# Macaron block: mixture-of-experts FFN, grouped-query rotary attention, second mixture-of-experts FFN

A Trainium2 kernel in raw Bass, and a series of changes to it. Each change is traced through the code, then its result is given.

Each FFN phase walks four batches of 512 tokens: LayerNorm on DVE and Pool, a router with top-2 gating, eight experts on PE with Silu on ACT, and DVE multiplies that build the weighted sum. The attention phase takes 16 steps (4 key/value groups by 4 batches) of four query heads: ACT copies a projection out, Pool (or DVE at the start) rotates it, PE computes scores, and DVE and ACT form the softmax. Most operands are split into a rounded lead part, written by ACT, and a rest, written by DVE or Pool, so that PE sums three products per term. Buffers are short rings (`rot`, `sm`, `pr`, `pt`, `kh`, `s_ring`), and within a phase every hand-over between engines is a count on a named semaphore such as `sum_done`, `qh_done`, `ql_done` or `z_done`. Loops over the middle trips are hardware loops, with the first trip, and mostly the last, peeled.

## The inputs

The reference program's inputs, by name, type and shape:

~~~text
L0_attn_x: float32 [4, 512, 256]
L0_attn_wq: float32 [2048, 256]
L0_attn_wk: float32 [512, 256]
L0_attn_wv: float32 [512, 256]
L0_attn_wo: float32 [256, 2048]
L0_attn_key_weights: float32 [16]
L0_ffn_router_w: float32 [256, 8]
L0_ffn_router_b: float32 [8]
L0_ffn_expert_w: float32 [8, 256, 256]
L0_ffn_expert_b: float32 [8, 256]
L0_ffn_proj_w: float32 [256, 256]
L0_ffn_proj_b: float32 [256]
L0_ffn_norm_w: float32 [256]
~~~

## The kernel

This version passes the check below. Parts that the changes do not touch are left out, as marked.

~~~python
from contextlib import ExitStack
import numpy as np
import concourse.bass as bass
from concourse import mybir
F32 = mybir.dt.float32
F32R = mybir.dt.float32r
U32 = mybir.dt.uint32
ALU = mybir.AluOpType
ACT = mybir.ActivationFunctionType
P = 128
D = 256
C = D // P
BATCH, SEQ = 4, 512
TOKENS = BATCH * SEQ
TILES = TOKENS // P
BT = SEQ // P
HEADS, KV, HD = 16, 4, 128
G = HEADS // KV
NR = G + 1
E = 8
LN_EPS = 1e-5
RMS_EPS = 1e-6
QKV = (G + 2) * HD
GW = C * QKV + G * D
COLS = C * E + C * D + E * C
ROWS = 2 * D + 2 * E + HEADS
BIG = 1e30
ROPE_BASE = 10000.0
# ... lines 29 to 34 left out
def ffn_phase(nc, tag, d, shared, step_sems, passed, first, split, out):
    x, ident, z, zh, zl, e_raw, wa_hi, wa_lo, cosT, sinT, ga, gb, gc, vT = shared
    raw_done, vt_done, wb_in, swap_in = step_sems
    with ExitStack() as ctx:
        def sb(name, shape, dt=F32):
            return ctx.enter_context(nc.sbuf_tensor(f"{tag}_{name}", shape, dt))
        def ps(name, shape):
            return ctx.enter_context(nc.psum_tensor(f"{tag}_{name}", shape, F32))
        def sem(name):
            return ctx.enter_context(nc.semaphore(f"{tag}_{name}"))
# ... lines 45 to 100 left out
        RING = len(ex_ps)
# ... lines 102 to 104 left out
        SUMS = (1, 2, 3, 5, 7)
        ACC = C * len(SUMS)
        PAIRS = C * 2
        GATE = 20
        LAST = BATCH - 1
        J0 = 0 if first else 1
        def block_of(j):
            return j - BATCH if isinstance(j, int) and j >= BATCH else j
# ... lines 113 to 116 left out
            def load_group(i):
                sp.dma_start(a_raw[:], d["attn_w"][bass.ds(i, 1)].rearrange("o p n -> (o p) n")).then_inc(a_in, 16)
# ... lines 119 to 170 left out
        def _(pool):
# ... lines 172 to 175 left out
            pool.tensor_tensor(warm[:, 1], warm[:, 0], mhalf[:], ALU.pow).then_inc(half_set, 1)
            def rstd(j):
                pool.wait_ge(ln_var, j - J0 + 1)
                pool.tensor_tensor(rs[:], ve[:], mhalf[:], ALU.pow).then_inc(rstd_done, 1)
# ... lines 180 to 194 left out
            def add_rows(i):
                pool.wait_ge(xn_done, BT * i + BT)
                xb = x[:, bass.ds(i * BT, BT), :]
                pool.tensor_tensor(xb, xb, y[:], ALU.add).then_inc(x_done, 1)
            def body(i, prev, more):
                if more or first:
                    rstd(i + 1)
# ... lines 202 to 236 left out
        def _(dve):
            dve.sem_inc(mult_done, MULT0)
            def norm_stats(j):
                b, k = block_of(j), (j - J0) * BT
                if isinstance(j, int) and j >= BATCH:
                    dve.wait_ge(x_done, X0 + b + 1)
                for t in range(BT):
                    dve.bn_stats(st[:, t, :], x[:, bass.ds(b * BT + t, 1), :]).then_inc(ln_stats, 1)
                dve.wait_ge(ln_stats, k + BT).then_inc(passed, 1)
                for t in range(BT):
                    dve.bn_aggr(mv[:, t, :], st[:, t, :]).then_inc(ln_aggr, 1)
                dve.wait_ge(ln_aggr, k + BT)
                dve.tensor_scalar(ve[:], mv[:, :, 1], LN_EPS, None, ALU.add).then_inc(ln_var, 1)
            def norm_rows(j):
                b = block_of(j)
                dve.wait_ge(rstd_done, j - J0 + 1)
                if isinstance(j, int) and j > BATCH:
                    dve.wait_ge(tz_done, C * j)
                elif not isinstance(j, int) or j > 0:
                    dve.wait_ge(zres_done, j)
                for t in range(BT):
                    dve.tensor_scalar(z[:, t, :], x[:, bass.ds(b * BT + t, 1), :], mv[:, t, 0:1], rs[:, t:t + 1],
                                      ALU.subtract, ALU.mult).then_inc(z_done, 1)
            def z_rest(j):
                for c in range(C):
                    dve.wait_ge(zhi_done, C * (j - J0) + c + 1)
                    to = bass.ds(block_of(j) * SEQ, SEQ)
                    dve.tensor_tensor(zl[:, c, to], t_ps[c][:], zh[:, c, to].bitcast(F32), ALU.subtract).then_inc(zlo_done, 1)
            def gating(j):
                g = GATE * j
# ... lines 267 to 275 left out
                dve.wait_ge(gate, g + 6)
                dve.tensor_tensor(gap[:].unsqueeze(2), top[:, :, 0:1], top[:, :, 1:2], ALU.subtract).then_inc(gap_done, 1)
                for t in range(BT):
                    dve.max_index(topi[:, t, :], top[:, t, :], lg[:, t, :]).then_inc(gate, 1)
# ... lines 280 to 296 left out
                dve.tensor_copy(fw[:, :, 0:E], full_hi[:].bitcast(F32)).then_inc(gate, 1)
                dve.tensor_tensor(fw[:, :, E:2 * E], full[:], full_hi[:].bitcast(F32), ALU.subtract).then_inc(fw_done, 1)
            def expert_rest(e):
                dve.wait_ge(e_hi_done, e + 1)
                dve.tensor_tensor(e_lo[:, e, :], e_raw[:, e, :], e_hi[:, e, :].bitcast(F32), ALU.subtract).then_inc(e_lo_done, 1)
            def sum_rest(i):
                for f in range(C):
                    dve.wait_ge(chi_done, C * i + f + 1)
                    dve.tensor_tensor(cl[:, f, :], acc[:, f, :], ch[:, f, :].bitcast(F32), ALU.subtract).then_inc(clo_done, 1)
            def add_residual(i, u):
                if u == 0:
                    dve.wait_ge(x_done, X0 + i)
                    dve.wait_ge(zres_done, i + 1)
                dve.wait_ge(y_done, 2 * i + u + 1)
                dve.tensor_tensor(y[:, 2 * u:2 * u + 2, :], w_ps[u][:].rearrange("p (t d) -> p t d", t=2),
                                  zres[:, bass.ds((i % 2) * BT + 2 * u, 2), :], ALU.add).then_inc(yadd_done, 1)
            def mean_square(i):
                dve.wait_ge(sq_done, BT * i + BT)
                dve.tensor_scalar(ms[:], ss[:], 1.0 / D, RMS_EPS, ALU.mult, ALU.add).then_inc(rms, 1)
            def scale_rows(i):
                dve.wait_ge(rr_done, i + 1)
                for t in range(BT):
                    dve.scalar_tensor_tensor(out=y[:, t, :], in0=y[:, t, :], scalar=rr[:, t:t + 1], in1=n_w,
                                             op0=ALU.mult, op1=ALU.mult).then_inc(xn_done, 1)
            def group_rest(i, half):
                part = slice(half * GW // 2, (half + 1) * GW // 2)
                dve.wait_ge(a_hi_done, 2 * i + half + 1)
                dve.tensor_tensor(a_lo[:, part], a_raw[:, part], a_hi[:, part].bitcast(F32), ALU.subtract).then_inc(a_lo_done, 1)
            def body(i, prev, more):
                if not prev:
                    norm_stats(i + 1)
                gating(i)
                if prev:
                    sum_rest(i - 1)
                    if more or first:
                        norm_stats(i + 1)
                    add_residual(i - 1, 0)
                    add_residual(i - 1, 1)
                else:
                    norm_rows(i + 1)
                    expert_rest(4)
                    expert_rest(5)
                group_at = (E - 2, E - 1) if more else (2, 3)
                for e in range(E):
                    for f in range(C):
                        n = C * e + f
                        dve.wait_ge(silu_done, SILU0 + C * E * i + n + 1)
                        if f == 0:
                            dve.wait_ge(sel_done, E * i + e + 1)
                        if e in (3, 4, 5, 7):
                            dve.wait_ge(acc_done, ACC * i + C * (3 if e == 7 else e - 3) + f + 1)
                        if e == 6:
                            dve.wait_ge(pair_done, PAIRS * i + f + 1)
                        to = acc[:, f, :] if e == 0 else u_ring[n % 4][:]
                        dve.tensor_tensor(to, s_ring[n % 4][:], w_ps[e % 2][:], ALU.mult).then_inc(mult_done, 1)
                    if e == 0 and prev:
                        mean_square(i - 1)
                    if e == 0 and prev and (more or first):
                        norm_rows(i + 1)
                    if e == 0 and not prev:
                        expert_rest(6)
                        expert_rest(7)
                        dve.wait_ge(e_hi_done, E + 1)
                        dve.tensor_tensor(p_lo[:], p_raw, p_hi[:].bitcast(F32), ALU.subtract).then_inc(p_split, 1)
                    if e == 2 and prev:
                        scale_rows(i - 1)
                    if e == 4 and (more or first):
                        z_rest(i + 1)
                    if e in (5, 7):
                        dve.wait_ge(mult_done, MULT0 + C * E * i + C * e + C)
                        for f in range(C):
                            even, odd = u_ring[(C * (e - 1) + f) % 4], u_ring[(C * e + f) % 4]
                            dve.tensor_tensor(odd[:], odd[:], even[:], ALU.add).then_inc(pair_done, 1)
                    if first and e in group_at:
                        group_rest(i, group_at.index(e))
                if not more:
                    dve.wait_ge(pair_done, PAIRS * i + PAIRS)
                    dve.wait_ge(acc_done, ACC * i + ACC - C)
                    for f in range(C):
                        dve.tensor_tensor(acc[:, f, :], acc[:, f, :], u_ring[(C * (E - 1) + f) % 4][:], ALU.add).then_inc(acc_done, 1)
            if not first:
                expert_rest(0)
            dve.memset(fw[:], 0.0).then_inc(setup, 1)
            dve.memset(r_hl[:].bitcast(F32), 0.0).then_inc(setup, 1)
# ... lines 381 to 388 left out
            dve.wait_ge(r_split, 2)
            dve.tensor_tensor(r_hl[:, :, E:2 * E], r_raw, r_hl[:, :, 0:E].bitcast(F32), ALU.subtract).then_inc(r_split, 1)
            if first:
                norm_rows(0)
# ... lines 393 to 431 left out
        def _(act):
            act.sem_inc(silu_done, SILU0)
            def z_lead(j):
                for c in range(C):
                    act.wait_ge(tz_done, C * (j - J0) + c + 1)
                    act.activation(zh[:, c, bass.ds(block_of(j) * SEQ, SEQ)], t_ps[c][:], ACT.Copy).then_inc(zhi_done, 1)
            def logits_out(j):
                act.wait_ge(rout_done, j + 1)
                act.activation(rT[:], t_ps[0][0:2 * E, :], ACT.Copy).then_inc(rT_done, 1)
            def half_tanh(j):
                act.wait_ge(gap_done, j + 1)
                act.activation(th[:], gap[:], ACT.Tanh, scale=0.5).then_inc(tanh_done, 1)
            def weights_out(j):
                act.wait_ge(tw_done, j + 1)
                act.activation(wT[:], t_ps[0][0:2 * E, :], ACT.Copy).then_inc(wT_done, 1)
            def expert_lead(e):
                if first:
                    act.wait_ge(e_in[e], 16)
                act.activation(e_hi[:, e, :], e_raw[:, e, :], ACT.Copy).then_inc(e_hi_done, 1)
            def silu(i, e, chunks=range(C)):
                for f in chunks:
                    n = C * e + f
                    act.wait_ge(ex_done, C * E * i + n + 1)
                    act.wait_ge(mult_done, C * E * i + n + 1)
                    act.activation(s_ring[n % 4][:], ex_ps[n % RING][:], ACT.Silu,
                                   bias=e_bias[:, n:n + 1]).then_inc(silu_done, 1)
            def sum_lead(i):
                for f in range(C):
                    act.wait_ge(acc_done, ACC * i + ACC - C + f + 1)
                    act.activation(ch[:, f, :], acc[:, f, :], ACT.Copy).then_inc(chi_done, 1)
            def squares(i):
                for t in range(BT):
                    act.wait_ge(yadd_done, 2 * i + t // 2 + 1)
                    act.activation(sq[:, t, :], y[:, t, :], ACT.Square, accum_out=ss[:, t:t + 1]).then_inc(sq_done, 1)
            def group_lead(i, half):
# ... lines 467 to 470 left out
                part = slice(half * GW // 2, (half + 1) * GW // 2)
                act.activation(a_hi[:, part], a_raw[:, part], ACT.Copy).then_inc(a_hi_done, 1)
            def step_out(k):
                act.wait_ge(ex_done, C * E * BATCH + k + 1)
                if k < NR:
                    if k == 0:
                        act.wait_ge(a_lo_done, C * KV)
                    act.activation(raw[k], ex_ps[k % RING][:], ACT.Copy).then_inc(raw_done, 1)
                else:
                    act.activation(vT[:], ex_ps[k % RING][:], ACT.Copy).then_inc(vt_done, 1)
            def body(i, prev, more):
                if first or prev:
                    logits_out(i)
                silu(i, 0)
                if not (first or prev):
                    logits_out(i)
                silu(i, 1, (0,))
                if prev:
                    silu(i, 1, (1,))
                    half_tanh(i)
                    sum_lead(i - 1)
                    weights_out(i)
                    squares(i - 1)
                else:
                    half_tanh(i)
                    silu(i, 1, (1,))
                    expert_lead(4)
                    expert_lead(5)
                    weights_out(i)
                    expert_lead(6)
                    expert_lead(7)
                    act.activation(p_hi[:], p_raw, ACT.Copy).then_inc(e_hi_done, 1)
                group_at = (E - 3, E - 2) if more else (2, 3)
                for e in range(2, E):
                    silu(i, e)
                    if e == 4 and (more or first):
                        z_lead(i + 1)
                    if first and e in group_at:
                        group_lead(i, group_at.index(e))
            if not first:
                expert_lead(0)
            act.wait_ge(half_set, 2)
            act.activation(warm[:, 2], warm[:, 0], ACT.Silu).then_inc(half_set, 1)
            if first:
                z_lead(0)
            for e in range(0 if first else 1, E // 2):
                expert_lead(e)
            act.wait_ge(cols_in, 16)
            body(0, False, True)
# ... lines 520 to 532 left out
        def _(pe):
# ... lines 534 to 541 left out
            def router(j):
                if first or not (isinstance(j, int) and j == 0):
                    pe.wait_ge(zlo_done, C * (j - J0) + C)
                b = bass.ds(j * SEQ, SEQ)
                for c in range(C):
                    pe.matmul(t_ps[0][:], r_hl[:, c, :], zh[:, c, b], start=(c == 0), stop=False)
                    r = pe.matmul(t_ps[0][:], r_h0[:, c, :], zl[:, c, b], start=False, stop=(c == C - 1))
                r.then_inc(rout_done, 1)
            def logits_back(j):
                pe.wait_ge(rT_done, j + 1).then_inc(passed, 1)
                for t in range(BT):
                    r = pe.transpose(t_ps[1][:, t * 2 * E:(t + 1) * 2 * E], rT[:, t * P:(t + 1) * P], ident[0:2 * E, 0:2 * E])
                r.then_inc(tb_done, 1)
            def weights_T(j):
                pe.wait_ge(fw_done, j + 1)
                for t in range(BT):
                    r = pe.transpose(t_ps[0][:, t * P:(t + 1) * P], fw[:, t, :], ident[:])
                r.then_inc(tw_done, 1)
            def expert(i, e):
                if isinstance(i, int) and i == 0:
                    pe.wait_ge(e_lo_done, e + 1)
                for f in range(C):
                    n = C * e + f
                    pe.wait_ge(silu_done, C * E * i + n + 1)
                    bank = ex_ps[n % RING][:]
                    b = bass.ds(i * SEQ, SEQ)
                    for c in range(C):
                        w = slice(c * D + f * P, c * D + (f + 1) * P)
                        pe.matmul(bank, e_hi[:, e, w], zh[:, c, b], start=(c == 0), stop=False)
                        pe.matmul(bank, e_hi[:, e, w], zl[:, c, b], start=False, stop=False)
                        r = pe.matmul(bank, e_lo[:, e, w], zh[:, c, b], start=False, stop=(c == C - 1))
                    r.then_inc(ex_done, 1)
            def select(i, e, prev):
                if e == 0:
                    pe.wait_ge(wT_done, i + 1)
                if e < 2 and prev:
                    pe.wait_ge(yadd_done, 2 * (i - 1) + e + 1)
                if e >= 2:
                    pe.wait_ge(mult_done, MULT0 + C * E * i + C * (e - 1))
                pe.matmul(w_ps[e % 2][:], pick[:, e, :], wT[:], start=True, stop=True).then_inc(sel_done, 1)
            def project(i):
                if isinstance(i, int) and i == LAST:
                    pe.wait_ge(mult_done, MULT0 + C * E * BATCH)
                pe.wait_ge(clo_done, C * i + C)
                for u in range(2):
                    for t in range(2):
                        tok = slice((2 * u + t) * P, (2 * u + t + 1) * P)
                        o = w_ps[u][:, t * D:(t + 1) * D]
                        for f in range(C):
                            pe.matmul(o, ch[:, f, tok], p_hi[:, f, :], start=(f == 0), stop=False)
                            pe.matmul(o, ch[:, f, tok], p_lo[:, f, :], start=False, stop=False)
                            r = pe.matmul(o, cl[:, f, tok], p_hi[:, f, :], start=False, stop=(f == C - 1))
                    r.then_inc(y_done, 1)
# ... lines 595 to 606 left out
            def body(i, prev, more):
                if first or prev:
                    router(i)
                    expert(i, 0)
                    logits_back(i)
                    expert(i, 1)
                else:
                    expert(i, 0)
                    pe.wait_ge(r_split, 3)
                    router(i)
                    expert(i, 1)
                    logits_back(i)
                expert(i, 2)
                weights_T(i)
                if prev:
                    project(i - 1)
                else:
                    pe.wait_ge(pick_done, 1)
                select(i, 0, prev)
                expert(i, 3)
                select(i, 1, prev)
                if more or first:
                    transpose_z(i + 1)
                select(i, 2, prev)
                expert(i, 4)
                select(i, 3, prev)
                expert(i, 5)
                select(i, 4, prev)
                expert(i, 6)
                select(i, 5, prev)
                select(i, 6, prev)
                expert(i, 7)
                select(i, 7, prev)
            if first:
                pe.wait_ge(ident_in, 16)
                transpose_z(0)
                pe.wait_ge(r_split, 3)
            body(0, False, True)
            pe.wait_ge(p_split, 1)
            with pe.Fori(1, LAST) as i:
                body(i, True, True)
# ... lines 648 to 659 left out
def attention_phase(nc, d, shared, step_sems, passed, split):
# ... lines 661 to 663 left out
    with ExitStack() as ctx:
        def sb(name, shape, dt=F32):
            return ctx.enter_context(nc.sbuf_tensor(f"at_{name}", shape, dt))
        def ps(name, shape):
            return ctx.enter_context(nc.psum_tensor(f"at_{name}", shape, F32))
        def sem(name):
            return ctx.enter_context(nc.semaphore(f"at_{name}"))
        STEPS = KV * BATCH
        OFF = [P * (i * (i + 1) // 2) for i in range(BT)]
        TRI = OFF[-1] + BT * P
        QT = (3, 2, 0, 1)
        FILL = (((0, 0, 4 * P),), ((1, 0, 3 * P), (3, 3 * P, P)), ((2, 0, 2 * P),))
        NF = len(FILL)
        FCOL, FLEN = (0, SEQ, 2 * SEQ), (SEQ, SEQ, 2 * P)
# ... lines 678 to 696 left out
        PLACE = {3: (0, 0), 2: (1, 0), 0: (1, 3 * P), 1: (2, 0)}
# ... lines 698 to 706 left out
        NORMS = ((0, BATCH - 2, pj), (1, BATCH - 1, pj), (2, 0, sc[:2]))
        EARLY = 3
# ... lines 709 to 712 left out
        BANK = {K: 0, Q0: 1, V: 0, Q1: 1, VT: 0, Q2: 1, Q3: 1}
        OUT_BANK = (1, 0)
        QFILL = (K, Q0, Q1, Q2, Q3)
        NEXT = (Q1, V, "W0", "W1", Q2, Q3, "K", "Q0", VT)
        BEFORE = 3
        FULL, BASE = len(NEXT), BEFORE + len(NEXT) - 2
        TAIL = BASE + FULL * (STEPS - 3)
# ... lines 720 to 737 left out
        def _(sp):
# ... lines 739 to 746 left out
            FIRST, LATER = slice(0, 2 * HD), slice(2 * HD, QKV)
# ... lines 748 to 774 left out
        def _(pool):
            def rest(s, r):
                pool.wait_ge(qh_done, NR * s + r + 1)
                to, lead = ((kl, kh) if r == 0 else (ql, qh))
                k = bass.ds(s % 2, 1) if r == 0 else slice(r - 1, r)
                pool.tensor_tensor(to[:, k, :], rot[r % 2][:].unsqueeze(1), lead[:, k, :].bitcast(F32),
                                   ALU.subtract).then_inc(ql_done, 1)
            def rotate(s, r):
                if r >= 2:
                    pool.wait_ge(ql_done, NR * s + r - 1)
                elif not (isinstance(s, int) and s == 0):
                    pool.wait_ge(ql_done, NR * s)
                pool.wait_ge(raw_done, NR * s + r + 1)
                pool.tensor_tensor(rot[r % 2][:], raw[r], cosT[:], ALU.mult)
                pool.wait_ge(swap_in[r], 32 * s + 32)
                pool.tensor_tensor(swap[r], swap[r], sinT[:], ALU.mult).then_inc(sin_done, 1)
                pool.wait_ge(sin_done, NR * s + r + 1)
                if isinstance(s, int) and s == 0 and r == EARLY:
                    pool.wait_ge(qh_done, EARLY)
                pool.tensor_tensor(rot[r % 2][:], rot[r % 2][:], swap[r], ALU.add).then_inc(sum_done, 1)
            def rstd(k):
                pool.wait_ge(ln_var, k + 1)
                pool.tensor_tensor(rs[:, k], ve[:, k], mhalf[:], ALU.pow).then_inc(rstd_done, 1)
            def rope(s):
                rotate(s, 0)
                for r in range(1, NR):
                    rest(s, r - 1)
                    rotate(s, r)
            pool.memset(mhalf[:], -0.5).then_inc(half_set, 1)
            pool.wait_ge(half_set, 1)
            pool.sem_inc(sin_done, EARLY)
            rotate(0, EARLY)
            pool.wait_ge(ql_done, EARLY)
            for r in range(EARLY + 1, NR):
                rest(0, r - 1)
                rotate(0, r)
            rstd(0)
            rstd(1)
            with pool.Fori(1, STEPS) as s:
                rest(s - 1, NR - 1)
                rope(s)
            rest(STEPS - 1, NR - 1)
            rstd(2)
        @block.vector
        def _(dve):
            dve.sem_inc(wa_in, WA0)
            dve.sem_inc(lo_done, LO0)
            dve.sem_inc(ol_done, OL0)
            def norm_stats(k, b, banks):
                if k == 2:
                    dve.wait_ge(xu_done, 2 * (STEPS - BATCH + b + 1))
                for t in range(BT):
                    dve.bn_stats(st[:, t, :], x[:, b * BT + t, :]).then_inc(ln_stats, 1)
                dve.wait_ge(ln_stats, k * BT + BT)
                for t in range(BT):
                    dve.bn_aggr(mv[:, k, t, :], st[:, t, :]).then_inc(ln_aggr, 1)
                dve.wait_ge(ln_aggr, k * BT + BT)
                dve.tensor_scalar(ve[:, k], mv[:, k, :, 1], LN_EPS, None, ALU.add).then_inc(ln_var, 1)
            def norm_rows(k, b, banks):
                dve.wait_ge(rstd_done, k + 1)
                if k == 1:
                    dve.wait_ge(tz_done, C)
                for t in range(BT):
                    dve.tensor_scalar(z[:, t, :], x[:, b * BT + t, :], mv[:, k, t, 0:1], rs[:, k, t:t + 1],
                                      ALU.subtract, ALU.mult).then_inc(z_done, 1)
            def z_rest(k, b, banks):
                for c in range(C):
                    dve.wait_ge(zhi_done, C * k + c + 1)
                    to = slice(b * SEQ, (b + 1) * SEQ)
                    dve.tensor_tensor(zl[:, c, to], banks[c][:], zh[:, c, to].bitcast(F32), ALU.subtract).then_inc(zlo_done, 1)
            def mask_min(n, h):
                for k, i in enumerate(QT):
                    bank, col = PLACE[i]
                    if k == 0 and not (isinstance(n, int) and n < 2):
                        dve.wait_ge(ex_done, BT * (n - 1)).then_inc(passed, 1)
                    if col == 0:
                        dve.wait_ge(sc_ready, 3 * n + bank + 1).then_inc(passed, 1)
                    w = (i + 1) * P
                    dve.tensor_tensor_reduce(out=sm[h % 2][:, OFF[i]:OFF[i] + w], in0=sc[bank][:, col:col + w],
                                             in1=mask[:, SEQ - w:SEQ], scale=1.0, scalar=3e38, op0=ALU.add, op1=ALU.min,
                                             accum_out=low[h % 2][:, i:i + 1]).then_inc(mx_done, 1)
            def normalise(n, h):
                dve.wait_ge(ex_done, BT * n + BT)
                dve.reciprocal(inv[h % 2][:], tot[h % 2][:]).then_inc(inv_done, 1)
                dve.wait_ge(inv_done, n + 1)
                for i in range(BT):
                    a = pr[h % 2][:, OFF[i]:OFF[i] + (i + 1) * P]
                    dve.tensor_scalar(a, a, inv[h % 2][:, i:i + 1], None, ALU.mult).then_inc(nm_done, 1)
            def prob_rest(n, h, k):
                dve.wait_ge(hi_done, NF * n + k + 1)
                cols = slice(FCOL[k], FCOL[k] + FLEN[k])
                dve.tensor_tensor(ptl[h % 2][:, cols], pt[(NF * h + k) % 2][:, 0:FLEN[k]], pth[h % 2][:, cols].bitcast(F32),
                                  ALU.subtract).then_inc(lo_done, 1)
            def out_rest(n, h):
                dve.wait_ge(oh_done, n + 1)
                dve.tensor_tensor(ol[:, h, :], o_ps[:], oh[:, h, :].bitcast(F32), ALU.subtract).then_inc(ol_done, 1)
            def value_rest(s):
                dve.wait_ge(vh_done, s + 1)
                dve.tensor_tensor(vl[:].rearrange("p t d -> p (t d)"), pj[BANK[VT]][:],
                                  vh[:].rearrange("p t d -> p (t d)").bitcast(F32), ALU.subtract).then_inc(vl_done, 1)
            def add_output(s, part=0):
                for u in range(2):
                    dve.wait_ge(pj_ready, out_fill(s, u) + 2 * part)
                    xb = x[:, bass.ds((s % BATCH) * BT + 2 * u, 2), :]
                    dve.tensor_tensor(xb, pj[OUT_BANK[u]][:].rearrange("p (t d) -> p t d", t=2), xb, ALU.add).then_inc(xu_done, 1)
            def step(s, first, last):
                for h in range(G):
                    n = G * s + h
                    h1, h2 = (h + 1) % G, (h + 2) % G
                    more1, more2 = not last or h + 1 < G, not last or h + 2 < G
                    if more2:
                        mask_min(n + 2, h2)
                    if more1:
                        prob_rest(n + 1, h1, 0)
                        prob_rest(n + 1, h1, 1)
                    if first and h < 2:
                        norm_rows(*NORMS[h])
                    if last and h == 2:
                        norm_rows(*NORMS[2])
                    if more2:
                        normalise(n + 2, h2)
                    if h == 0 and not first:
                        add_output(s - 1)
                    if last and h == 0:
                        norm_stats(*NORMS[2])
                    if h == G - 1 and last:
                        add_output(s)
                    out_rest(n, h)
                    if h == G - 1 and not last:
                        value_rest(s + 1)
                    if more1:
                        prob_rest(n + 1, h1, 2)
                    if first and h < 2:
                        z_rest(*NORMS[h])
                    if last and h == 2:
                        z_rest(*NORMS[2])
            def early_cos(r):
                dve.wait_ge(raw_done, r + 1)
                dve.tensor_tensor(rot[r % 2][:], raw[r], cosT[:], ALU.mult).then_inc(early, 1)
            def early_sum(r):
                dve.wait_ge(swap_in[r], 32)
                dve.tensor_tensor(swap[r], swap[r], sinT[:], ALU.mult).then_inc(early, 1)
                dve.wait_ge(early, 2 * r + 2)
                dve.tensor_tensor(rot[r % 2][:], rot[r % 2][:], swap[r], ALU.add).then_inc(sum_done, 1)
            def early_rest(r):
                to, lead = (kl[:, 0, :], kh[:, 0, :]) if r == 0 else (ql[:, r - 1, :], qh[:, r - 1, :])
                dve.wait_ge(qh_done, r + 1)
                dve.tensor_tensor(to, rot[r % 2][:], lead.bitcast(F32), ALU.subtract).then_inc(ql_done, 1)
            early_cos(0)
            early_sum(0)
            early_cos(1)
            early_sum(1)
            early_rest(0)
            early_rest(1)
            dve.wait_ge(ql_done, 1)
            early_cos(2)
            early_sum(2)
            early_rest(2)
            dve.wait_ge(mask_in, 16)
            mask_min(0, 0)
            norm_stats(*NORMS[0])
            normalise(0, 0)
            mask_min(1, 1)
            prob_rest(0, 0, 0)
            prob_rest(0, 0, 1)
            norm_stats(*NORMS[1])
            normalise(1, 1)
            prob_rest(0, 0, 2)
            value_rest(0)
            step(0, True, False)
            with dve.Fori(1, STEPS - 1) as s:
                step(s, False, False)
            step(STEPS - 1, False, True)
            add_output(STEPS - 1, 1)
        @block.scalar
        def _(act):
            def z_lead(k, b, banks):
                for c in range(C):
                    act.wait_ge(tz_done, C * k + c + 1)
                    act.activation(zh[:, c, b * SEQ:(b + 1) * SEQ], banks[c][:], ACT.Copy).then_inc(zhi_done, 1)
            def raw_out(s, r):
                if not (isinstance(s, int) and s == 0):
                    act.wait_ge(sum_done, NR * (s - 1) + r + 1)
                act.wait_ge(pj_ready, proj_fill(s, QFILL[r]))
                act.activation(raw[r], pj[BANK[QFILL[r]]][:], ACT.Copy).then_inc(raw_done, 1)
            def rotated_lead(s, r):
                act.wait_ge(sum_done, NR * s + r + 1)
                to = kh[:, bass.ds(s % 2, 1), :] if r == 0 else qh[:, r - 1:r, :]
                act.activation(to, rot[r % 2][:].unsqueeze(1), ACT.Copy).then_inc(qh_done, 1)
            def value_out(s):
                act.wait_ge(pj_ready, proj_fill(s, V))
                act.activation(vT[:], pj[BANK[V]][:], ACT.Copy).then_inc(vt_done, 1)
            def value_lead(s):
                act.wait_ge(pj_ready, proj_fill(s, VT))
                act.activation(vh[:].rearrange("p t d -> p (t d)"), pj[BANK[VT]][:], ACT.Copy).then_inc(vh_done, 1)
            def exps(n, h, tiles=QT):
                for i in tiles:
                    k = QT.index(i)
                    act.wait_ge(mx_done, BT * n + k + 1)
                    if k == 0 and not (isinstance(n, int) and n < 2):
                        act.wait_ge(pt_ready, NF * (n - 1))
                    cols = slice(OFF[i], OFF[i] + (i + 1) * P)
                    act.activation(pr[h % 2][:, cols], sm[h % 2][:, cols], ACT.Exp, bias=low[h % 2][:, i:i + 1],
                                   scale=-1.0, accum_out=tot[h % 2][:, i:i + 1]).then_inc(ex_done, 1)
            def prob_lead(n, h, k):
                act.wait_ge(pt_ready, NF * n + k + 1)
                cols = slice(FCOL[k], FCOL[k] + FLEN[k])
                act.activation(pth[h % 2][:, cols], pt[(NF * h + k) % 2][:, 0:FLEN[k]], ACT.Copy).then_inc(hi_done, 1)
            def out_lead(n, h):
                act.wait_ge(o_ready, n + 1)
                act.activation(oh[:, h, :], o_ps[:], ACT.Copy).then_inc(oh_done, 1)
            def step(s, first, ahead):
                for h in range(G):
                    n = G * s + h
                    h1, h2 = (h + 1) % G, (h + 2) % G
                    more1, more2 = ahead or h + 1 < G, ahead or h + 2 < G
                    if more2:
                        exps(n + 2, h2, QT[:1])
                    if more1:
                        prob_lead(n + 1, h1, 0)
                    if more2:
                        exps(n + 2, h2, QT[1:2])
                    if more1:
                        prob_lead(n + 1, h1, 1)
                    if h == 0 and ahead:
                        raw_out(s + 1, 2)
                        value_out(s + 1)
                    if more2:
                        exps(n + 2, h2, QT[2:])
                    if h in (1, 2) and ahead:
                        raw_out(s + 1, h + 2)
                    if h == G - 1 and ahead == 2:
                        raw_out(s + 2, 0)
                        raw_out(s + 2, 1)
                    if h == 0 and ahead:
                        rotated_lead(s + 1, 0)
                    if h == 0 and ahead and not first:
                        rotated_lead(s + 1, 1)
                    out_lead(n, h)
                    if h == G - 1 and ahead:
                        value_lead(s + 1)
                    if more1:
                        prob_lead(n + 1, h1, 2)
                    if h > 0 and ahead:
                        rotated_lead(s + 1, h + 1)
                    if first and h < 2:
                        z_lead(*NORMS[h])
                    if first and h == 0:
                        rotated_lead(s + 1, 1)
                    if not ahead and h == 2:
                        z_lead(*NORMS[2])
            act.wait_ge(half_set, 1)
            act.activation(warm[:], mhalf[:], ACT.Exp).then_inc(half_set, 1)
            rotated_lead(0, 0)
            rotated_lead(0, 1)
            raw_out(1, 0)
            raw_out(1, 1)
            rotated_lead(0, 2)
            rotated_lead(0, 3)
            exps(0, 0)
            value_lead(0)
            prob_lead(0, 0, 0)
            prob_lead(0, 0, 1)
            rotated_lead(0, 4)
            exps(1, 1)
            prob_lead(0, 0, 2)
            step(0, True, 2)
            with act.Fori(1, STEPS - 2) as s:
                step(s, False, 2)
            step(STEPS - 2, False, 1)
            step(STEPS - 1, False, 0)
        @block.tensor
        def _(pe):
            def transpose_z(k, b, banks):
                pe.wait_ge(z_done, BT * k + BT)
                if k == 0:
# ... lines 1051 to 1059 left out
            def project(s, fill, col):
                b = bass.ds((s % BATCH) * SEQ, SEQ)
                (hi, lo), col = (wa, col) if col < 2 * HD else (wb, col - 2 * HD)
                w = slice(col, col + HD)
                bank = pj[BANK[fill]][:]
                for c in range(C):
                    pe.matmul(bank, hi[:, c, w], zh[:, c, b], start=(c == 0), stop=False)
                    pe.matmul(bank, hi[:, c, w], zl[:, c, b], start=False, stop=False)
                    r = pe.matmul(bank, lo[:, c, w], zh[:, c, b], start=False, stop=(c == C - 1))
                r.then_inc(pj_ready, 1)
# ... lines 1070 to 1098 left out
            def scores(n, s, h):
                pe.wait_ge(ql_done, NR * s + h + 2)
                key_row = bass.ds(s % 2, 1)
                for i in QT:
# ... lines 1103 to 1113 left out
            def transpose_p(n, h, fills):
                for k in fills:
                    if k == 0:
                        pe.wait_ge(nm_done, BT * n + BT)
                    pe.wait_ge(lo_done, NF * n + k + 1)
                    for kt, col, _ in FILL[k]:
                        for i in range(kt, BT):
# ... lines 1121 to 1123 left out
            def weigh(n, s, h):
# ... lines 1125 to 1127 left out
                for k in range(NF):
                    pe.wait_ge(lo_done, LO0 + NF * n + k + 1)
                    for kt, col, w in FILL[k]:
                        o = o_ps[:, kt * P:SEQ]
# ... lines 1132 to 1137 left out
            def output(s, heads=range(G)):
                pe.wait_ge(wo_in, 32 * (s // BATCH) + 32)
                pe.wait_ge(ol_done, OL0 + G * s + heads[-1] + 1)
                for u in range(2):
                    if isinstance(s, int) and s == STEPS - 1:
                        pe.wait_ge(xu_done, 2 * (s if heads[0] else s - 1) + u + 1)
                    elif isinstance(s, int) and s == STEPS - 2:
                        if u == 0:
# ... lines 1146 to 1159 left out
                    r.then_inc(pj_ready, 1)
            def step(s, first, ahead):
                for h in range(G):
                    n = G * s + h
                    h1, h2 = (h + 1) % G, (h + 2) % G
                    more1, more2 = ahead or h + 1 < G, ahead or h + 2 < G
                    if more2:
                        scores(n + 2, s if h + 2 < G else s + 1, h2)
                    if more1:
                        transpose_p(n + 1, h1, (0, 1))
                    if h == 0:
                        if ahead:
                            query(s + 1, 1)
                            value(s + 1)
                        if not first:
                            output(s - 1)
                    elif h < G - 1 and ahead:
                        if first:
                            pe.wait_ge(zlo_done, C * h)
                        query(s + 1, h + 1)
                    elif ahead == 2:
                        key(s + 2)
                        query(s + 2, 0)
                    elif h == G - 1 and not ahead:
                        output(s, range(G - 1))
                    weigh(n, s, h)
                    if h == G - 1 and ahead:
                        value_T(s + 1, ahead == 2)
                    if more1:
                        transpose_p(n + 1, h1, (2,))
                    if first and h < 2:
                        transpose_z(*NORMS[h])
                    if not ahead and h == 2:
                        transpose_z(*NORMS[2])
# ... lines 1194 to 1205 left out
def macaron_kernel(nc, d, out):
    with ExitStack() as ctx:
        shared = [ctx.enter_context(nc.sbuf_tensor(name, shape, dt)) for name, shape, dt in (
# ... lines 1209 to 1222 left out
        step_sems = [ctx.enter_context(nc.semaphore(n)) for n in
# ... lines 1224 to 1226 left out
        passed = ctx.enter_context(nc.semaphore("passed"))
        split = nc.dram_tensor("attn_split", [KV, 2, P, GW], F32, kind="Internal").ap()
# ... lines 1229 to 1248 left out
def kernel(**inputs):
# ... lines 1250 to 1272 left out
    d = {k: nc.dram_tensor(f"in_{k}", v.shape, mybir.dt.from_np(v.dtype), kind="ExternalInput").ap() for k, v in arrays.items()}
    out = nc.dram_tensor("out_x", (TOKENS, D), F32, kind="ExternalOutput").ap()
# ... lines 1275 to 1278 left out
~~~

## The check

Each version is built for the chip and then run in the instruction-level simulator with its race detector on. The run must end, and the outputs must be finite and agree with the reference within bounds. A version can fail by a data race (a PSUM bank conflict among them), a semaphore race, a deadlock, NaN or inf, wrong values, a read of memory that it has not written, or a refusal by the build. The simulator fills memory that was never written with NaN and refuses most reads of bytes that still belong to an earlier tile.

## Change 1, to the kernel above

~~~diff
--- before.py
+++ after.py
@@ -323,19 +323,19 @@
                 dve.wait_ge(a_hi_done, 2 * i + half + 1)
                 dve.tensor_tensor(a_lo[:, part], a_raw[:, part], a_hi[:, part].bitcast(F32), ALU.subtract).then_inc(a_lo_done, 1)
             def body(i, prev, more):
-                if not prev:
-                    norm_stats(i + 1)
                 gating(i)
                 if prev:
                     sum_rest(i - 1)
-                    if more or first:
-                        norm_stats(i + 1)
+                else:
+                    for e in range(E // 2, E):
+                        expert_rest(e)
+                    dve.wait_ge(e_hi_done, E + 1)
+                    dve.tensor_tensor(p_lo[:], p_raw, p_hi[:].bitcast(F32), ALU.subtract).then_inc(p_split, 1)
+                if more or first:
+                    norm_stats(i + 1)
+                if prev:
                     add_residual(i - 1, 0)
                     add_residual(i - 1, 1)
-                else:
-                    norm_rows(i + 1)
-                    expert_rest(4)
-                    expert_rest(5)
                 group_at = (E - 2, E - 1) if more else (2, 3)
                 for e in range(E):
                     for f in range(C):
@@ -351,13 +351,8 @@
                         dve.tensor_tensor(to, s_ring[n % 4][:], w_ps[e % 2][:], ALU.mult).then_inc(mult_done, 1)
                     if e == 0 and prev:
                         mean_square(i - 1)
-                    if e == 0 and prev and (more or first):
+                    if e == 0 and (more or first):
                         norm_rows(i + 1)
-                    if e == 0 and not prev:
-                        expert_rest(6)
-                        expert_rest(7)
-                        dve.wait_ge(e_hi_done, E + 1)
-                        dve.tensor_tensor(p_lo[:], p_raw, p_hi[:].bitcast(F32), ALU.subtract).then_inc(p_split, 1)
                     if e == 2 and prev:
                         scale_rows(i - 1)
                     if e == 4 and (more or first):
@@ -616,13 +611,16 @@
                     router(i)
                     expert(i, 1)
                     logits_back(i)
-                expert(i, 2)
+                if prev:
+                    expert(i, 2)
                 weights_T(i)
                 if prev:
                     project(i - 1)
                 else:
                     pe.wait_ge(pick_done, 1)
                 select(i, 0, prev)
+                if not prev:
+                    expert(i, 2)
                 expert(i, 3)
                 select(i, 1, prev)
                 if more or first:
@@ -804,12 +802,11 @@
             pool.wait_ge(half_set, 1)
             pool.sem_inc(sin_done, EARLY)
             rotate(0, EARLY)
-            pool.wait_ge(ql_done, EARLY)
+            rstd(0)
+            rstd(1)
             for r in range(EARLY + 1, NR):
                 rest(0, r - 1)
                 rotate(0, r)
-            rstd(0)
-            rstd(1)
             with pool.Fori(1, STEPS) as s:
                 rest(s - 1, NR - 1)
                 rope(s)
@@ -887,16 +884,12 @@
                     if more1:
                         prob_rest(n + 1, h1, 0)
                         prob_rest(n + 1, h1, 1)
-                    if first and h < 2:
-                        norm_rows(*NORMS[h])
-                    if last and h == 2:
-                        norm_rows(*NORMS[2])
+                    if first and h == 0:
+                        norm_rows(*NORMS[0])
                     if more2:
                         normalise(n + 2, h2)
                     if h == 0 and not first:
                         add_output(s - 1)
-                    if last and h == 0:
-                        norm_stats(*NORMS[2])
                     if h == G - 1 and last:
                         add_output(s)
                     out_rest(n, h)
@@ -906,6 +899,11 @@
                         prob_rest(n + 1, h1, 2)
                     if first and h < 2:
                         z_rest(*NORMS[h])
+                        if h == 0:
+                            norm_rows(*NORMS[1])
+                    if last and h == 1:
+                        norm_stats(*NORMS[2])
+                        norm_rows(*NORMS[2])
                     if last and h == 2:
                         z_rest(*NORMS[2])
             def early_cos(r):
@@ -1007,8 +1005,8 @@
                         raw_out(s + 2, 0)
                         raw_out(s + 2, 1)
                     if h == 0 and ahead:
-                        rotated_lead(s + 1, 0)
-                    if h == 0 and ahead and not first:
+                        if not first:
+                            rotated_lead(s + 1, 0)
                         rotated_lead(s + 1, 1)
                     out_lead(n, h)
                     if h == G - 1 and ahead:
@@ -1019,8 +1017,6 @@
                         rotated_lead(s + 1, h + 1)
                     if first and h < 2:
                         z_lead(*NORMS[h])
-                    if first and h == 0:
-                        rotated_lead(s + 1, 1)
                     if not ahead and h == 2:
                         z_lead(*NORMS[2])
             act.wait_ge(half_set, 1)
@@ -1038,6 +1034,7 @@
             rotated_lead(0, 4)
             exps(1, 1)
             prob_lead(0, 0, 2)
+            rotated_lead(1, 0)
             step(0, True, 2)
             with act.Fori(1, STEPS - 2) as s:
                 step(s, False, 2)
~~~

The first FFN body defers `norm_stats`, `norm_rows` and `expert(i, 2)`, and the attention phase reorders `rstd`, norms and `rotated_lead`, dropping Pool's `ql_done` wait. Two things are to be checked: whether `early_rest(2)` is complete before `rest(0, EARLY)` raises `ql_done`, and whether everything that `rotated_lead(1, 0)` waits for before `step(0, True, 2)` can finish without a later ACT instruction.

DVE issues `early_rest(2)`, which raises `ql_done` to 3, then `mask_min(1, 1)`, then `norm_stats(*NORMS[1])`. `mask_min(1, 1)` waits for `sc_ready` at 4 to 6, and the `scores` call behind those counts opens with `pe.wait_ge(ql_done, NR * s + h + 2)`, here 3. Pool's `rstd(1)` waits for `ln_var` at 2, which only the second `norm_stats` supplies. So `rest(0, EARLY)` raises `ql_done` to 4 after DVE's third increment and after PE's wait for it.

`rotated_lead(1, 0)` waits for `sum_done` at 6, from Pool's `rotate(1, 0)`. Ahead of it `rest(0, 4)` needs `qh_done` at 5, from `rotated_lead(0, 4)`. `rotate(1, 0)` needs `raw_done` at 6, five from `step_out` and one from `raw_out(1, 0)`, and `swap_in[0]` at 64, a DMA count.

`rstd(1)` needs DVE past `normalise(0, 0)` and `prob_rest(0, 0, 1)`, fed by `exps(0, 0)` and `prob_lead(0, 0, 1)`, both issued above `rotated_lead(0, 4)`. Every ACT instruction in this chain precedes `rotated_lead(1, 0)`.

Verdict: it passes the check.

Result: the version passed the check.

## Change 2, to the kernel above

~~~diff
--- before.py
+++ after.py
@@ -448,8 +448,8 @@
                 if first:
                     act.wait_ge(e_in[e], 16)
                 act.activation(e_hi[:, e, :], e_raw[:, e, :], ACT.Copy).then_inc(e_hi_done, 1)
-            def silu(i, e, chunks=range(C)):
-                for f in chunks:
+            def silu(i, e):
+                for f in range(C):
                     n = C * e + f
                     act.wait_ge(ex_done, C * E * i + n + 1)
                     act.wait_ge(mult_done, C * E * i + n + 1)
@@ -484,22 +484,17 @@
                 silu(i, 0)
                 if not (first or prev):
                     logits_out(i)
-                silu(i, 1, (0,))
+                silu(i, 1)
+                half_tanh(i)
                 if prev:
-                    silu(i, 1, (1,))
-                    half_tanh(i)
                     sum_lead(i - 1)
-                    weights_out(i)
+                else:
+                    for e in range(E // 2, E):
+                        expert_lead(e)
+                    act.activation(p_hi[:], p_raw, ACT.Copy).then_inc(e_hi_done, 1)
+                weights_out(i)
+                if prev:
                     squares(i - 1)
-                else:
-                    half_tanh(i)
-                    silu(i, 1, (1,))
-                    expert_lead(4)
-                    expert_lead(5)
-                    weights_out(i)
-                    expert_lead(6)
-                    expert_lead(7)
-                    act.activation(p_hi[:], p_raw, ACT.Copy).then_inc(e_hi_done, 1)
                 group_at = (E - 3, E - 2) if more else (2, 3)
                 for e in range(2, E):
                     silu(i, e)
~~~

In the FFN's ACT body, `silu(i, 1)` runs whole before `half_tanh`, and in the first body `expert_lead` 4 to 7 and `p_hi` come before `weights_out`. Two things are to be checked: whether `silu(i, 1)` can complete without anything that follows `half_tanh`, and whether `e_hi_done` still reaches each count that `expert_rest` and `p_lo` wait for without DVE and ACT blocking each other.

`silu(0, 1)` covers n = 2 and 3, each waiting for `ex_done` and `mult_done` at n + 1. The experts behind `ex_done` need `silu_done` at 3 and 4, met by `SILU0` alone, and `e_lo_done` at 2, which chunk 0 already needed above `half_tanh`. The first multiply waits for `sel_done`, hence for `wT_done` from `weights_out(0)`. The kernel before the change already issued both chunks above `weights_out`, so `MULT0` alone covers `mult_done` at 4. Nothing below `half_tanh` is needed. With `prev` true, the ACT order is unaltered.

`expert_lead(4)` to `expert_lead(7)` and `p_hi` raise `e_hi_done` to 5, 6, 7, 8 and 9. `expert_rest(e)` waits for e + 1, and `p_lo` for `E + 1` = 9. These five ACT instructions wait at most for the DMA counts `e_in[e]`.

ACT's next wait, `tw_done` in `weights_out(0)`, follows `weights_T(0)`, which needs `fw_done`; `gating(0)` raises that above `expert_rest(4)`. When DVE reaches `expert_rest(6)`, its counts already stand, so no wait closes a circle.

Verdict: it passes the check.

Result: the version passed the check.

## Change 3, on top of change 1

~~~diff
--- before.py
+++ after.py
@@ -443,8 +443,8 @@
                 if first:
                     act.wait_ge(e_in[e], 16)
                 act.activation(e_hi[:, e, :], e_raw[:, e, :], ACT.Copy).then_inc(e_hi_done, 1)
-            def silu(i, e, chunks=range(C)):
-                for f in chunks:
+            def silu(i, e):
+                for f in range(C):
                     n = C * e + f
                     act.wait_ge(ex_done, C * E * i + n + 1)
                     act.wait_ge(mult_done, C * E * i + n + 1)
@@ -479,22 +479,17 @@
                 silu(i, 0)
                 if not (first or prev):
                     logits_out(i)
-                silu(i, 1, (0,))
+                silu(i, 1)
+                half_tanh(i)
                 if prev:
-                    silu(i, 1, (1,))
-                    half_tanh(i)
                     sum_lead(i - 1)
-                    weights_out(i)
+                else:
+                    for e in range(E // 2, E):
+                        expert_lead(e)
+                    act.activation(p_hi[:], p_raw, ACT.Copy).then_inc(e_hi_done, 1)
+                weights_out(i)
+                if prev:
                     squares(i - 1)
-                else:
-                    half_tanh(i)
-                    silu(i, 1, (1,))
-                    expert_lead(4)
-                    expert_lead(5)
-                    weights_out(i)
-                    expert_lead(6)
-                    expert_lead(7)
-                    act.activation(p_hi[:], p_raw, ACT.Copy).then_inc(e_hi_done, 1)
                 group_at = (E - 3, E - 2) if more else (2, 3)
                 for e in range(2, E):
                     silu(i, e)
@@ -802,11 +797,11 @@
             pool.wait_ge(half_set, 1)
             pool.sem_inc(sin_done, EARLY)
             rotate(0, EARLY)
-            rstd(0)
-            rstd(1)
             for r in range(EARLY + 1, NR):
                 rest(0, r - 1)
                 rotate(0, r)
+            rstd(0)
+            rstd(1)
             with pool.Fori(1, STEPS) as s:
                 rest(s - 1, NR - 1)
                 rope(s)
~~~

ACT runs `silu(i, 1)` whole and all remaining `expert_lead` calls before `weights_out`, and Pool's `rstd(0)` and `rstd(1)` move behind the `rest`/`rotate` loop. Two things are to be checked: whether `early_rest(2)` is ordered before `rest(0, EARLY)` increments `ql_done`, and whether `e_hi_done` reaches every count that DVE's `expert_rest` waits for while `weights_out` comes later.

`early_rest(2)` on DVE waits for `qh_done` at 3 and raises `ql_done` from 2 to 3. Pool's `rotate(0, EARLY)` waits for `ql_done` at 2, `raw_done` at 4, `swap_in[3]`, `sin_done` at 4 and `qh_done` at 3. `rest(0, EARLY)` then waits only for `qh_done` at 4, from `rotated_lead(0, 3)`, which needs `sum_done` at 4, Pool's own sum. In the version it starts from, both `rstd` calls stood between and waited for `ln_var`, which DVE raises behind `early_rest(2)`. They now follow the loop, so nothing orders Pool's increment after DVE's third.

PE's `scores` for head 1 of step 0 waits for `ql_done` at 0 + 1 + 2 = 3. Either engine's increment can meet it. If Pool's lands first, PE goes on before `ql[:, 1, :]` is written, a hazard on a chip too.

`e_hi_done` is in order: `expert_lead(4)` to `expert_lead(7)` and `p_hi` raise it to 5 through 9 above `weights_out`, waiting at most for `e_in` DMAs. The fault is the semaphore race on `ql_done`.

Verdict: it fails with a semaphore race.

Result: the version failed with a semaphore race.

~~~text
SemaphoreRace: Pool (I-2363) increments semaphore 203:at_ql_done from 3 to 4 and is not ordered after PE (I-3518)'s wait for it >= 3, which can be met by DVE (I-2492) (incremented it to 3) and also by this update: on hardware the wait may pass after either.
~~~

## Change 4, on top of change 1

~~~diff
--- before.py
+++ after.py
@@ -443,8 +443,8 @@
                 if first:
                     act.wait_ge(e_in[e], 16)
                 act.activation(e_hi[:, e, :], e_raw[:, e, :], ACT.Copy).then_inc(e_hi_done, 1)
-            def silu(i, e, chunks=range(C)):
-                for f in chunks:
+            def silu(i, e):
+                for f in range(C):
                     n = C * e + f
                     act.wait_ge(ex_done, C * E * i + n + 1)
                     act.wait_ge(mult_done, C * E * i + n + 1)
@@ -479,22 +479,17 @@
                 silu(i, 0)
                 if not (first or prev):
                     logits_out(i)
-                silu(i, 1, (0,))
+                silu(i, 1)
+                half_tanh(i)
                 if prev:
-                    silu(i, 1, (1,))
-                    half_tanh(i)
                     sum_lead(i - 1)
-                    weights_out(i)
+                else:
+                    for e in range(E // 2, E):
+                        expert_lead(e)
+                    act.activation(p_hi[:], p_raw, ACT.Copy).then_inc(e_hi_done, 1)
+                weights_out(i)
+                if prev:
                     squares(i - 1)
-                else:
-                    half_tanh(i)
-                    silu(i, 1, (1,))
-                    expert_lead(4)
-                    expert_lead(5)
-                    weights_out(i)
-                    expert_lead(6)
-                    expert_lead(7)
-                    act.activation(p_hi[:], p_raw, ACT.Copy).then_inc(e_hi_done, 1)
                 group_at = (E - 3, E - 2) if more else (2, 3)
                 for e in range(2, E):
                     silu(i, e)
@@ -802,11 +797,12 @@
             pool.wait_ge(half_set, 1)
             pool.sem_inc(sin_done, EARLY)
             rotate(0, EARLY)
-            rstd(0)
-            rstd(1)
+            pool.wait_ge(ql_done, EARLY)
             for r in range(EARLY + 1, NR):
                 rest(0, r - 1)
                 rotate(0, r)
+            rstd(0)
+            rstd(1)
             with pool.Fori(1, STEPS) as s:
                 rest(s - 1, NR - 1)
                 rope(s)
@@ -884,8 +880,10 @@
                     if more1:
                         prob_rest(n + 1, h1, 0)
                         prob_rest(n + 1, h1, 1)
-                    if first and h == 0:
-                        norm_rows(*NORMS[0])
+                    if first and h < 2:
+                        norm_rows(*NORMS[h])
+                    if last and h == 2:
+                        norm_rows(*NORMS[2])
                     if more2:
                         normalise(n + 2, h2)
                     if h == 0 and not first:
~~~

ACT's first FFN body is regrouped, Pool waits on `ql_done` again with `rstd` after the loop, and DVE's `step` gets `norm_rows` calls before `normalise`. Two things are to be checked: whether `z` and `z_done` advance once per `NORMS` entry, as `transpose_z` assumes, and whether Pool's wait for `ql_done` to reach `EARLY` is met by DVE alone.

`transpose_z` opens with `pe.wait_ge(z_done, BT * k + BT)`: 4, 8 and 12 for the three entries. In step 0 DVE runs `norm_rows(*NORMS[0])` (`z_done` 4), then `norm_rows(*NORMS[1])` below `z_rest` at `h == 0` (8), and the added `if first and h < 2:` runs `norm_rows(*NORMS[1])` again at `h == 1` (12). The repeat waits for `rstd_done` at 2 and `tz_done` at 2, both already met. PE's `transpose_z(*NORMS[1])` passes at 8 and can read `z` while the repeat writes the same rows. Its read is ordered after the first write only, a data race on `z`.

The repeat stores equal values, since `x`, `mv` and `rs` for that block are unchanged. The count, however, stays four ahead: the 12 that `transpose_z(*NORMS[2])` waits for stands before its rows are written, and the last step normalises `NORMS[2]` twice. That second fault lies 15 steps later.

Pool's wait for `ql_done` at 3 is met by `early_rest(0)`, `early_rest(1)` and `early_rest(2)` alone, because Pool's first increment stands below it.

Verdict: it fails with a data race.

Result: the version failed with a data race.

~~~text
RaceCondition: Single-core race (core 0)
READ(z) without proper synchronization with prior op WRITE(z) which is DVE instruction #423, but this READ is only synchronized with DVE instructions through #421.
Prior Instruction I-2605 : DVE TensorScalarPtr wait:S[at_tz_done]>=2 out=[dt.float32@z_set:[[1024, 128], [1, 256]]] in=[dt.float32@x_set+3072:[[4096, 128], [1, 256]], dt.float32@at_mv_set+8:[[24, 128], [1, 1]], dt.float32@at_rs_set+4:[[12, 128], [1, 1]]] op0=AluOpType.subtract reverse0=False op1=AluOpType.mult reverse1=False apply_transpose=False is_tensor_scalar_addr=False is_scalar_tensor_tensor=False is_tensor_tensor_scan=False negate_second_output=False  update:S[at_z_done]++1
[cut]
~~~

## Change 5, on top of change 1

~~~diff
--- before.py
+++ after.py
@@ -443,8 +443,8 @@
                 if first:
                     act.wait_ge(e_in[e], 16)
                 act.activation(e_hi[:, e, :], e_raw[:, e, :], ACT.Copy).then_inc(e_hi_done, 1)
-            def silu(i, e, chunks=range(C)):
-                for f in chunks:
+            def silu(i, e):
+                for f in range(C):
                     n = C * e + f
                     act.wait_ge(ex_done, C * E * i + n + 1)
                     act.wait_ge(mult_done, C * E * i + n + 1)
@@ -479,22 +479,17 @@
                 silu(i, 0)
                 if not (first or prev):
                     logits_out(i)
-                silu(i, 1, (0,))
+                silu(i, 1)
+                half_tanh(i)
                 if prev:
-                    silu(i, 1, (1,))
-                    half_tanh(i)
                     sum_lead(i - 1)
-                    weights_out(i)
+                else:
+                    for e in range(E // 2, E):
+                        expert_lead(e)
+                    act.activation(p_hi[:], p_raw, ACT.Copy).then_inc(e_hi_done, 1)
+                weights_out(i)
+                if prev:
                     squares(i - 1)
-                else:
-                    half_tanh(i)
-                    silu(i, 1, (1,))
-                    expert_lead(4)
-                    expert_lead(5)
-                    weights_out(i)
-                    expert_lead(6)
-                    expert_lead(7)
-                    act.activation(p_hi[:], p_raw, ACT.Copy).then_inc(e_hi_done, 1)
                 group_at = (E - 3, E - 2) if more else (2, 3)
                 for e in range(2, E):
                     silu(i, e)
@@ -802,11 +797,12 @@
             pool.wait_ge(half_set, 1)
             pool.sem_inc(sin_done, EARLY)
             rotate(0, EARLY)
-            rstd(0)
-            rstd(1)
+            pool.wait_ge(ql_done, EARLY)
             for r in range(EARLY + 1, NR):
                 rest(0, r - 1)
                 rotate(0, r)
+            rstd(0)
+            rstd(1)
             with pool.Fori(1, STEPS) as s:
                 rest(s - 1, NR - 1)
                 rope(s)
~~~

ACT runs all remaining `expert_lead` calls before `weights_out`, and Pool waits for `ql_done` to reach `EARLY`, then runs `rstd(0)` and `rstd(1)` after the `rest`/`rotate` loop. Two things are to be checked: whether `rotated_lead(1, 0)` can get its `sum_done` count with both `rstd` calls ahead of it on Pool, and whether `expert_rest` and `weights_out` leave DVE, PE and ACT without a cyclic wait.

`rotated_lead(1, 0)` waits for `sum_done` at 6. Pool reaches that sum through `rest(0, 3)`, `rotate(0, 4)`, `rstd(0)`, `rstd(1)`, `rest(0, 4)` and `rotate(1, 0)`. `rstd(1)` waits for `ln_var` at 2; DVE raises it after `normalise(0, 0)`, `mask_min(1, 1)` and `prob_rest(0, 0, 1)`. The first needs `ex_done` at 4 from `exps(0, 0)`, and the last needs `hi_done` at 2 from `prob_lead(0, 0, 1)`. `mask_min(1, 1)` needs scores that wait for `ql_done` at 3, which DVE's own `early_rest(2)` supplies. `rest(0, 4)` needs `qh_done` at 5 from `rotated_lead(0, 4)`. All these ACT instructions are issued above `rotated_lead(1, 0)`, so the sixth sum arrives.

In the first FFN body DVE finishes `gating(0)`, raising `fw_done` to 1, before `expert_rest(4)` to `expert_rest(7)` and `p_lo` wait for `e_hi_done` at 5 through 9. ACT raises those counts after `half_tanh(0)`, whose `gap_done` comes from `gating(0)`, and before `weights_out(0)`. `weights_out(0)` waits for `weights_T(0)`, and PE needs only `fw_done` there. None of these waits needs a DVE instruction below `gating(0)`, so no cycle closes.

Verdict: it passes the check.

Result: the version passed the check.

## Change 6, on top of change 5

~~~diff
--- before.py
+++ after.py
@@ -606,16 +606,13 @@
                     router(i)
                     expert(i, 1)
                     logits_back(i)
-                if prev:
-                    expert(i, 2)
+                expert(i, 2)
                 weights_T(i)
                 if prev:
                     project(i - 1)
                 else:
                     pe.wait_ge(pick_done, 1)
                 select(i, 0, prev)
-                if not prev:
-                    expert(i, 2)
                 expert(i, 3)
                 select(i, 1, prev)
                 if more or first:
@@ -797,12 +794,11 @@
             pool.wait_ge(half_set, 1)
             pool.sem_inc(sin_done, EARLY)
             rotate(0, EARLY)
-            pool.wait_ge(ql_done, EARLY)
+            rstd(0)
+            rstd(1)
             for r in range(EARLY + 1, NR):
                 rest(0, r - 1)
                 rotate(0, r)
-            rstd(0)
-            rstd(1)
             with pool.Fori(1, STEPS) as s:
                 rest(s - 1, NR - 1)
                 rope(s)
@@ -880,8 +876,6 @@
                     if more1:
                         prob_rest(n + 1, h1, 0)
                         prob_rest(n + 1, h1, 1)
-                    if first and h == 0:
-                        norm_rows(*NORMS[0])
                     if more2:
                         normalise(n + 2, h2)
                     if h == 0 and not first:
@@ -923,18 +917,18 @@
             dve.wait_ge(ql_done, 1)
             early_cos(2)
             early_sum(2)
+            norm_stats(*NORMS[0])
             early_rest(2)
             dve.wait_ge(mask_in, 16)
             mask_min(0, 0)
-            norm_stats(*NORMS[0])
+            norm_stats(*NORMS[1])
             normalise(0, 0)
             mask_min(1, 1)
-            prob_rest(0, 0, 0)
-            prob_rest(0, 0, 1)
-            norm_stats(*NORMS[1])
+            norm_rows(*NORMS[0])
             normalise(1, 1)
-            prob_rest(0, 0, 2)
             value_rest(0)
+            for k in range(NF):
+                prob_rest(0, 0, k)
             step(0, True, False)
             with dve.Fori(1, STEPS - 1) as s:
                 step(s, False, False)
@@ -1001,8 +995,7 @@
                         raw_out(s + 2, 0)
                         raw_out(s + 2, 1)
                     if h == 0 and ahead:
-                        if not first:
-                            rotated_lead(s + 1, 0)
+                        rotated_lead(s + 1, 0)
                         rotated_lead(s + 1, 1)
                     out_lead(n, h)
                     if h == G - 1 and ahead:
@@ -1022,15 +1015,13 @@
             raw_out(1, 0)
             raw_out(1, 1)
             rotated_lead(0, 2)
-            rotated_lead(0, 3)
             exps(0, 0)
             value_lead(0)
-            prob_lead(0, 0, 0)
-            prob_lead(0, 0, 1)
+            exps(1, 1)
+            rotated_lead(0, 3)
+            for k in range(NF):
+                prob_lead(0, 0, k)
             rotated_lead(0, 4)
-            exps(1, 1)
-            prob_lead(0, 0, 2)
-            rotated_lead(1, 0)
             step(0, True, 2)
             with act.Fori(1, STEPS - 2) as s:
                 step(s, False, 2)
~~~

The first body's `expert(i, 2)` returns before `weights_T`, Pool's `ql_done` wait gives way to early `rstd` calls, and the attention prologue on DVE and ACT is reordered. Two things are to be checked: whether the `ln_var` waits order `early_rest(2)` before `rest(0, EARLY)` raises `ql_done`, and whether `exps(1, 1)` and `normalise(1, 1)` can finish before any `prob_lead` or `prob_rest`.

`norm_stats(*NORMS[0])` now stands above `early_rest(2)`, so `ln_var` at 1 says nothing about that rest. Pool also runs `rstd(1)` before its loop, and that waits for 2. DVE issues `early_rest(2)`, `mask_min(0, 0)` and then `norm_stats(*NORMS[1])`, whose last instruction raises `ln_var` to 2. The Trainium skill, page "PSUM — Partial Sum Buffer", states that VectorE's queue is strict FIFO. DVE's third `ql_done` increment therefore precedes Pool's fourth in `rest(0, EARLY)`.

`mask_min(1, 1)` waits for `sc_ready` at 4 to 6. It stood above `prob_rest(0, 0, 0)` in the version it starts from too, so those scores need no `prob_rest`. `exps(1, 1)` waits for `mx_done` at 5 to 8; with n < 2 it skips `pt_ready`. `normalise(1, 1)` waits for `ex_done` at 8, and `norm_rows(*NORMS[0])` above it for `rstd_done` at 1, which Pool raises before its loop.

Head 1 uses slot 1 of `sm`, `pr`, `tot` and `inv`, and head 0 uses slot 0. `pr[0]` thus stays intact until `prob_lead` and `prob_rest` run for fills 0 to 2.

Verdict: it passes the check.

Result: the version passed the check.

## Change 7, on top of change 5

~~~diff
--- before.py
+++ after.py
@@ -1001,8 +1001,8 @@
                         raw_out(s + 2, 0)
                         raw_out(s + 2, 1)
                     if h == 0 and ahead:
-                        if not first:
-                            rotated_lead(s + 1, 0)
+                        rotated_lead(s + 1, 0)
+                    if h == 0 and ahead and not first:
                         rotated_lead(s + 1, 1)
                     out_lead(n, h)
                     if h == G - 1 and ahead:
~~~

In ACT's `step`, `h == 0` now calls `rotated_lead(s + 1, 0)` in every step with `ahead`, and `rotated_lead(s + 1, 1)` only when not `first`. Two things are to be checked: whether every row of step 1 is led into `kh` or `qh` exactly once before its `qh_done` count, and whether `rot[0]` still holds row 0 whenever `rotated_lead(1, 0)` reads it.

ACT's prologue still ends with `rotated_lead(1, 0)`, which writes `kh` slot 1 and raises `qh_done` to 6. `step(0, True, 2)` now calls `rotated_lead(1, 0)` again at `h == 0`, while `not first` skips `rotated_lead(1, 1)`; `h` 1 to 3 lead rows 2 to 4. Row 0 is led twice and row 1 never.

The duplicate waits only for `sum_done` at 6, already met by `rotate(1, 0)`. Once `qh_done` is 6, Pool's `rest(1, 0)` reads `kh` slot 1 and raises `ql_done` to 6, a count that ACT does not wait for. The duplicate's write to `kh` and that read are unordered, a data race.

`rot[0]` still holds row 0 at the duplicate: `rotate(1, 2)` follows `rest(1, 1)`, which waits for `qh_done` at 7, and the duplicate itself supplies that. The `kh` bytes therefore come out equal on a chip. The second fault does harm there: `rest(1, 1)` passes on the duplicate's count while `qh[:, 0, :]` keeps step 0's lead. PE first uses that stale row for step 1's scores, after the race.

Verdict: it fails with a data race.

Result: the version failed with a data race.

~~~text
RaceCondition: Single-core race (core 0)
WRITE(at_kh) without proper synchronization with prior op READ(at_kh) which is Pool instruction #87, but this WRITE is only synchronized with Pool instructions through #86.
Prior Instruction I-2405 :  PL TensorTensor out=[dt.float32r@at_kl_set:R[Pool_tmp_2414][[1024, 128], [1, 512]]] in=[dt.float32@at_rot0_set:[[512, 128], [1, 512]], dt.float32@at_kh_set:R[Pool_tmp_2412][[1024, 128], [1, 512]]] op=AluOpType.subtract  update:S[at_ql_done]++1
Current Instruction I-3025 : ACT Activation wait:S[at_sum_done]>=6 out=[dt.float32r@at_kh_set+512:[[1024, 128], [1, 512]]] in=[dt.float32@at_rot0_set:[[512, 128], [1, 512]], 0, 1, 0] func=ActivationFunctionType.Copy  update:S[at_qh_done]++1
~~~

## Change 8, on top of change 5

~~~diff
--- before.py
+++ after.py
@@ -797,12 +797,11 @@
             pool.wait_ge(half_set, 1)
             pool.sem_inc(sin_done, EARLY)
             rotate(0, EARLY)
-            pool.wait_ge(ql_done, EARLY)
+            rstd(0)
+            rstd(1)
             for r in range(EARLY + 1, NR):
                 rest(0, r - 1)
                 rotate(0, r)
-            rstd(0)
-            rstd(1)
             with pool.Fori(1, STEPS) as s:
                 rest(s - 1, NR - 1)
                 rope(s)
@@ -880,8 +879,6 @@
                     if more1:
                         prob_rest(n + 1, h1, 0)
                         prob_rest(n + 1, h1, 1)
-                    if first and h == 0:
-                        norm_rows(*NORMS[0])
                     if more2:
                         normalise(n + 2, h2)
                     if h == 0 and not first:
@@ -923,18 +920,18 @@
             dve.wait_ge(ql_done, 1)
             early_cos(2)
             early_sum(2)
+            norm_stats(*NORMS[0])
             early_rest(2)
             dve.wait_ge(mask_in, 16)
             mask_min(0, 0)
-            norm_stats(*NORMS[0])
+            norm_stats(*NORMS[1])
             normalise(0, 0)
             mask_min(1, 1)
-            prob_rest(0, 0, 0)
-            prob_rest(0, 0, 1)
-            norm_stats(*NORMS[1])
+            norm_rows(*NORMS[0])
             normalise(1, 1)
-            prob_rest(0, 0, 2)
             value_rest(0)
+            for k in range(NF):
+                prob_rest(0, 0, k)
             step(0, True, False)
             with dve.Fori(1, STEPS - 1) as s:
                 step(s, False, False)
@@ -1001,8 +998,7 @@
                         raw_out(s + 2, 0)
                         raw_out(s + 2, 1)
                     if h == 0 and ahead:
-                        if not first:
-                            rotated_lead(s + 1, 0)
+                        rotated_lead(s + 1, 0)
                         rotated_lead(s + 1, 1)
                     out_lead(n, h)
                     if h == G - 1 and ahead:
@@ -1022,15 +1018,13 @@
             raw_out(1, 0)
             raw_out(1, 1)
             rotated_lead(0, 2)
-            rotated_lead(0, 3)
             exps(0, 0)
             value_lead(0)
-            prob_lead(0, 0, 0)
-            prob_lead(0, 0, 1)
+            exps(1, 1)
+            rotated_lead(0, 3)
+            for k in range(NF):
+                prob_lead(0, 0, k)
             rotated_lead(0, 4)
-            exps(1, 1)
-            prob_lead(0, 0, 2)
-            rotated_lead(1, 0)
             step(0, True, 2)
             with act.Fori(1, STEPS - 2) as s:
                 step(s, False, 2)
~~~

Pool's `ql_done` wait gives way to early `rstd` calls, and the attention prologue on DVE and ACT reorders `norm_stats`, `norm_rows`, `exps`, `prob_lead`, `prob_rest` and `rotated_lead`. Two things are to be checked: whether `early_rest(2)` is ordered before `rest(0, EARLY)` now that `norm_stats(*NORMS[0])` precedes it, and whether no wait in the new prologue needs a later instruction of its own engine.

DVE issues `norm_stats(*NORMS[0])`, `early_rest(2)`, `mask_min(0, 0)` and `norm_stats(*NORMS[1])` in that order. Pool runs `rstd(0)` and `rstd(1)` above its loop, waiting for `ln_var` at 1 and 2. Only the second count lies behind `early_rest(2)`, and Pool needs both. The Trainium skill, page "TensorE: Matmul & The Clock Gate", calls DVE strict FIFO, so `ql_done` stands at 3 before `rest(0, EARLY)` makes it 4.

On DVE, `early_rest(2)` needs `qh_done` 3 from `rotated_lead(0, 2)`, which needs `early_sum(2)`. `normalise(0, 0)` needs `exps(0, 0)`, which follows `mask_min(0, 0)`; `norm_rows(*NORMS[0])` needs Pool's `rstd(0)`. `normalise(1, 1)` needs `exps(1, 1)`, which follows `mask_min(1, 1)`. `value_rest(0)` needs `value_lead(0)`, issued above `exps(1, 1)`.

On ACT, `rotated_lead(0, 3)` needs `sum_done` 4 from `rotate(0, EARLY)`, above Pool's `rstd` calls. `prob_lead(0, 0, 2)` needs fill 2, which waits for `lo_done` at 3, so at most for `prob_rest` of fills 0 and 1, whose leads come first. `rotated_lead(0, 4)` needs `rotate(0, 4)`, behind `qh_done` 4. Each wait points at earlier work.

Verdict: it passes the check.

Result: the version passed the check.
